# A change to a kernel

A Trainium2 kernel in raw Bass. Each change is traced through the code before it is run; then its result is given, and at the end why.

## The inputs

The reference program's inputs, by name, type and shape:

~~~text
x: float32 [16, 128, 256]
ctx_2048: float32 [16, 128, 256]
mask_BxSxS2_ff0: float32 [16, 128, 128]
g_xattn: float32 [4]
g_ffn: float32 [4]
L0_xattn_Wq: float32 [512, 256]
L0_xattn_Wk: float32 [256, 64]
L0_xattn_Wv: float32 [256, 64]
L0_xattn_Wsk: float32 [256, 64]
L0_xattn_Wsv: float32 [256, 64]
L0_xattn_Wo: float32 [256, 256]
L0_ffn_router_w: float32 [8, 256]
L0_ffn_w1: float32 [8, 256, 128]
L0_ffn_w2: float32 [8, 256, 128]
L0_ffn_w3: float32 [8, 128, 256]
L1_xattn_gamma: float32 []
L1_ffn_gate_w: float32 [8, 256]
L1_ffn_expert_w: float32 [8, 256, 256]
L1_ffn_expert_b: float32 [8, 256]
L2_xattn_wq: float32 [256, 256]
L2_xattn_bq: float32 [256]
L2_xattn_wk: float32 [256, 256]
L2_xattn_bk: float32 [256]
L2_xattn_wv: float32 [256, 256]
L2_xattn_bv: float32 [256]
L2_xattn_wo: float32 [256, 256]
L2_xattn_bo: float32 [256]
L2_ffn_factors: float32 [8, 256, 256]
L2_ffn_bias: float32 [256]
L3_ffn_w12: float32 [8, 256, 256]
L3_ffn_w3: float32 [8, 256, 128]
L3_ffn_router_w: float32 [8, 256]
L3_ffn_expert_bias: float32 [8]
L3_ffn_sw1: float32 [1024, 256]
L3_ffn_sw2: float32 [1024, 256]
L3_ffn_sw3: float32 [256, 1024]
~~~

## The kernel

This version passes the check below. Parts that the changes do not touch are left out, as marked.

~~~python
import numpy as np
from contextlib import ExitStack
import concourse.bass as bass
from concourse import mybir
F32 = mybir.dt.float32
BF16 = mybir.dt.bfloat16
F32R = mybir.dt.float32r
U32 = mybir.dt.uint32
I32 = mybir.dt.int32
ALU = mybir.AluOpType
ACT = mybir.ActivationFunctionType
AX = mybir.AxisListType
NB = 16
T = 128
C = 256
NC = C // 128
# ... lines 17 to 40 left out
    def __init__(self, sem, per, credit=0, base=0):
        self.sem, self.per, self.credit = sem, per, base + credit
        self.given = credit
    def at(self, item, k):
        return item * self.per + (k + self.credit)
def bass_program(nc, a, out, n_stages=8):
    ctx = ExitStack()
    with ctx:
# ... lines 49 to 55 left out
        def bank(n, k=1):
            return psum[:, 512 * n:512 * (n + k)]
# ... lines 58 to 72 left out
        xn = sb("xn", [128, 2, 2, C])
# ... lines 74 to 89 left out
        PT = sb("PT", [128, 12 * 512])
# ... lines 91 to 93 left out
        ctxT = sb("ctxT", [128, 2, NC, T])
# ... lines 95 to 175 left out
        qpad = sb("qpad", [128, 16, 32])
# ... lines 177 to 191 left out
        def over(at, name, shape, dt=F32):
            return nc.alloc_sbuf_tensor_at(name, shape, dt, offset=at)
        W7 = 12288
        w7h = over(arena_at, "w7h", [128, W7], F32R)
        w7l = over(early, "w7l", [128, W7], F32R)
# ... lines 197 to 206 left out
        W7C = W7 // NB
        w7_raw01 = over(parts_at, "w7_raw", [128, 2, W7C])
        w7_raw2 = over(ebias_at, "w7_raw2", [128, W7C])
        cnat_more = over(cparts_at, "cnat_more", [128, 2, C])
        ctx_rows = [cnat[:, 0], cnat[:, 1], cnat_more[:, 0], cnat_more[:, 1]]
        w7_raw = [w7_raw01[:, 0], w7_raw01[:, 1], w7_raw2[:], PT[:, 4096:4096 + W7C]]
# ... lines 213 to 296 left out
        def stage_flags(s, names, n_items=NB):
            for n, per, credit in names:
                count = NB // 2 if n[-1] in "01" else NB if (n, per, credit) in LN else n_items
                if (n, credit) not in shared:
                    shared[n, credit] = [sem(n + (f"_{credit}" if credit else "")), 0]
                entry = shared[n, credit]
                f[s, n] = Flag(entry[0], per, credit, entry[1])
                entry[1] += per * count
        given = set()
        def give(eng, keys):
            for key in keys:
                fl = f.get(key)
                if fl and fl.given and (key[1], fl.given) not in given:
                    given.add((key[1], fl.given))
                    eng.sem_inc(fl.sem, fl.given)
        LN = [("stats", 1, 0), ("mv", 1, 0), ("veps", 1, 0), ("rstd", 1, 0), ("xn", 1, 0)]
        stage_flags(0, [
            ("ctx_loaded0", 16, 0), ("ctx_loaded1", 16, 0),
            ("stats", 1, 0), ("mv", 1, 0), ("veps", 1, 0), ("rstd", 1, 0), ("xn", 1, 0), ("xnT_psum", 1, 0), ("xnT", 1, 0),
            ("qkv_psum", 1, 0), ("qkv", 2, 0), ("qparts", 4, 0), ("kparts", 4, 0), ("placed", len(VALUE_ROWS), 0),
            ("kT_psum", 1, 0), ("qT_psum", 2, 0), ("qkT", 3, 0),
            ("sq", 5, 0), ("mx", 5, 0), ("mparts", 4, 0), ("mxT_psum", 1, 0), ("mxT", 1, 0),
            ("st", 4, 0), ("p", 4, 0), ("pv", 1, 0), ("pvc", 1, 0), ("pvT", 1, 0), ("rden", 1, 0), ("on", 1, 0), ("oT_psum", 1, 0), ("oT", 1, 0), ("y", 1, 0)])
        UP_RING, DISTANCE = 4, 3
        def ff_flags(s):
            names = LN + [("xnT_psum", 1, 0), ("xnT", 1, 0), ("y", {3: 4, 5: 1, 7: 8}[s], 4 if s == 7 else 0),
                          ("acc", {3: 17, 5: 1, 7: 1}[s], {3: 8, 5: 2, 7: 2}[s])]
            if s == 5:
                names += [("bias", 4, 0)]
            else:
                names += [("lg_psum", 1, 0), ("lg", 1, 1), ("xnTh", 1, 0), ("xnTl", 1, 0)]
            if s == 3:
                names += [("route", 7, 0), ("tanh", 1, 0), ("mparts", 4, 0), ("mxT_psum", 1, 0), ("mxT", 1, 0), ("pv", 1, 0)]
            if s == 7:
                names += [(n, 8, 0) for n in ("hh", "hl", "up", "silu")] + [("h", 8, UP_RING)]
            stage_flags(s, names, NB // 2)
        STEPS_R = 13
        def per_tile(name, per=1):
            return Flag(sem(name), per)
        fr_stats, fr_mv, fr_rstd, fr_xn = per_tile("fr_stats"), per_tile("fr_mv"), per_tile("fr_rstd", 3), per_tile("fr_xn")
        fr_xT_psum, fr_xT, fr_lg_psum, fr_lg = per_tile("fr_xT_psum"), per_tile("fr_xT"), per_tile("fr_lg_psum"), per_tile("fr_lg")
        route = per_tile("fr_route", STEPS_R)
        th_ready, place_psum = per_tile("th_ready"), per_tile("place_psum")
        count_psum, table_ready, zeroed = sem("count_psum"), sem("table_ready"), sem("zeroed")
        scattered = [sem(f"scattered{k}") for k in range(4)]
        gathered = [sem(f"gathered{k}") for k in range(4)]
        combined, summed, weighed = per_tile("combined"), per_tile("summed"), per_tile("weighed", 2)
        xt_in = [sem(f"xt_in{k}") for k in range(8)]
        y_out = [sem(f"y_out{k}") for k in range(3)]
        R7 = Flag(route.sem, 18, 0, STEPS_R * (NB // 2))
        th7, place7 = Flag(th_ready.sem, 1, 0, NB // 2), Flag(place_psum.sem, 1, 0, NB // 2)
        r7_stats, r7_mv, r7_rstd, r7_xn = (Flag(fl.sem, n, 0, NB * fl.per) for fl, n in ((fr_stats, 2), (fr_mv, 2), (fr_rstd, 4), (fr_xn, 2)))
        r7_xT_psum, r7_xT, r7_lg_psum, r7_lg = (Flag(fl.sem, 1, 0, NB) for fl in (fr_xT_psum, fr_xT, fr_lg_psum, fr_lg))
        combined7, summed7 = Flag(combined.sem, 1, 0, NB), Flag(summed.sem, 1, 0, NB)
        tile_flags = ["xT_psum", "xT", "xTl", "up", "silu", "uh", "qT_psum", "hh", "hl", "pvT", "pvc"]
        stage_flags(1, [(n, 1, 0) for n in tile_flags], N_TILES)
        tile_flags7 = ["xT_psum", "xT", "qT_psum", "q_psum", "k_psum", "pvc", "pvT", "mxT_psum", "oT", "oT_psum", "on"]
        stage_flags(2, LN + [("parts", 4, 0), ("q_stored0", 16, 0), ("q_stored1", 16, 0), ("v_loaded0", 16, 0), ("v_loaded1", 16, 0), ("v", 1, 0),
                             ("sq", 4, 0), ("mx", 4, 0), ("mparts", 4, 0), ("mxT_psum", 1, 0), ("mxT", 2, 0), ("st", 8, 0), ("p", 8, 0),
                             ("pv", 1, 0), ("rden", 1, 0), ("on", 1, 0)])
        sel2_in = sem("sel2_in")
        k_in2, q_in2 = ([sem(f"{n}_in2_{u}") for u in range(3)] for n in "kq")
        ff_flags(3)
        stage_flags(4, LN + [("ctx_loaded0", 16, 0), ("ctx_loaded1", 16, 0), ("msk_loaded0", 32, 0), ("msk_loaded1", 32, 0), ("msk", 2, 0), ("quant", 6, 0), ("xT_psum", 1, 0), ("xT", 1, 0), ("q_psum", 1, 0), ("k_psum", 1, 0),
                             ("qdve", 3, 0), ("k", 2, 0), ("qT_psum", 1, 0), ("qT", 1, 0), ("sq", 1, 0), ("mx", 2, 0), ("mparts", 4, 0),
# ... lines 362 to 368 stand in the diff
            def __init__(self, st, base, names, weights, buffers):
                self.st, self.base = st, base
                (self.t_psum, self.t_high, self.t_low, self.u_psum, self.u_silu, self.u_h, self.h_psum, self.h_high, self.h_low,
                 self.d_psum, self.d_out) = (f[st, n] for n in names)
                self.wh, self.wl = weights
                self.xt, self.xTh, self.xTl, self.silt, self.ht, self.hTh, self.hTl, self.yt = buffers
            def loaded(self, j):
                return 16 * (j // 8 + 1 + (self.base and (N_TILES - j % 8 + 7) // 8))
            def stored(self, n):
                return 16 * (n + self.base * (N_TILES // 3))
        L1 = TileLoop(1, 0, tile_flags, (w1h, w1l), (xt, xTh, xTl, silt, ht, hTh1, hTl1, yt))
        L7 = TileLoop(8, 1, tile_flags7, (w7h, w7l), (xt7, xTh7, xTl7, silt7, ht7, hTh7, hTl7, yt7))
        ends[0] = (x_done.sem, NB)
        ends[1] = (L1.d_out.sem, L1.d_out.at(N_TILES, 0))
        for s in (3, 5, 7):
            fl = f[s, "acc"]
            ends[s] = (fl.sem, fl.at(NB // 2, 0))
        for n, s in enumerate((2, 4, 6)):
            ends[s] = (x_done.sem, NB * (n + 2))
        block = ctx.enter_context(nc.Block())
        def plain(eng):
            eng.sem_inc(waited, 1)
        def s0_sp_first(sp):
            for b in range(2):
                sp.dma_start(ctxT[:, b], a["ctxT"][:, b]).then_inc(f[0, f"ctx_loaded{b}"].sem, 16)
        def s0_sp(sp):
            F = lambda n: f[0, n]
            def load(b, s):
                sp.dma_start(ctxT[:, s], a["ctxT"][:, b]).then_inc(F(f"ctx_loaded{s}").sem, 16)
            def clear(q, half):
                if q > 0 or half > 0:
                    sp.wait_ge(zeroed, 32 * q + 16 * half)
                else:
                    sp.wait_ge(zero_ready, 2)
                e = TOP_E // 2
                if q < NB:
                    rows = xs[0:TOP_E * REGION].rearrange("(e q p) d -> q p e d", e=TOP_E, p=T)[q]
                else:
                    rows = xs[TOP_E * REGION:].rearrange("(e p) d -> p e d", p=T)
                sp.dma_start(rows[:, e * half:e * (half + 1)], qpad[:, 0:8].rearrange("p h w -> p (h w)").unsqueeze(1).to_broadcast([T, e, C])).then_inc(zeroed, 16)
            def weights(k):
                m = 10240 // W13_PIECES
                sp.dma_start(arena[:, m * k:m * (k + 1)], a["w13"][:, m * k:m * (k + 1)]).then_inc(w_loaded[1], 16)
            def behind(b, k):
                sp.wait_ge(F("mx").sem, F("mx").at(b, k))
            for n in range(NB):
                sp.wait_ge(F("qkv_psum").sem, F("qkv_psum").at(n, 1))
                if n < NB - 2:
                    load(n + 2, n % 2)
                if n >= 1:
# ... lines 419 to 486 left out
        def front_route(dve, q, k, gate):
# ... lines 488 to 502 left out
            elif k == 2:
                o = V.tensor_tensor(dl[:], v8[:, :, 1:2], v8[:, :, 0:1], ALU.subtract)
# ... lines 505 to 548 left out
        def front_table(dve, k, counts, base):
# ... lines 550 to 559 left out
            elif k == 2:
                o = V.tensor_scalar(n, n_tiles[:, 3], MAGIC, float(T), ALU.subtract, ALU.mult)
# ... lines 562 to 577 left out
        def result_rows(dve, k, base):
# ... lines 579 to 582 left out
            if k == 0:
                o = V.tensor_tensor(shift, upto, n, ALU.subtract)
            elif k == 1:
                o = V.tensor_tensor(n_tiles[:, 3], shift, region0, ALU.subtract)
# ... lines 587 to 598 left out
        def unit_low(dve, e):
            k = slice(UNIT * e, UNIT * (e + 1))
            dve.wait_ge(w1_high, e + 1)
            nc.vector.tensor_tensor(w1l[:, k], arena[:, k], w1h[:, k].bitcast(F32), ALU.subtract).then_inc(w1_low, 1)
# ... lines 603 to 636 left out
        def ln_stats(s, dve, b, slot, i4):
            F = lambda n: f[s, n]
            nc.vector.bn_stats(stats[:, i4], x[:, b]).then_inc(F("stats").sem, 1)
            dve.wait_ge(F("stats").sem, F("stats").at(b, 1))
            plain(dve)
            nc.vector.bn_aggr(mv[:, i4], stats[:, i4]).then_inc(F("mv").sem, 1)
        def ln_apply(s, dve, b, i4, out_):
            F = lambda n: f[s, n]
            dve.wait_ge(F("rstd").sem, F("rstd").at(b, 1))
            nc.vector.tensor_scalar(out_, x[:, b], mv[:, i4, 0:1], rstd[:, i4], ALU.subtract, ALU.mult).then_inc(F("xn").sem, 1)
        def rstd_step(st, pool):
            F = lambda n: f[st, n]
            def rs(b, s):
                pool.wait_ge(F("mv").sem, F("mv").at(b, 1))
                plain(pool)
                nc.gpsimd.tensor_scalar(veps[:, s], mv[:, s, 1:2], EPS_LN, None, ALU.add).then_inc(F("veps").sem, 1)
                pool.wait_ge(F("veps").sem, F("veps").at(b, 1))
                nc.gpsimd.tensor_tensor(rstd[:, s], veps[:, s], minus_half[:], ALU.pow).then_inc(F("rstd").sem, 1)
            return rs
        def pool_stage(st, pool):
            rs = rstd_step(st, pool)
            step = 4 if st % 2 else 2
            with pool.Fori(0, NB // step) as i:
                for u in range(step):
                    rs(i * step + u, u)
        def split3(V, eng, src, dst, res, fl, item, k0=0):
            if V is nc.gpsimd:
                plain(eng)
            V.tensor_copy(dst(0), src).then_inc(fl.sem, 1)
            eng.wait_ge(fl.sem, fl.at(item, k0 + 1))
            V.tensor_tensor(res, src, dst(0), ALU.subtract).then_inc(fl.sem, 1)
            eng.wait_ge(fl.sem, fl.at(item, k0 + 2))
            if V is nc.gpsimd:
                plain(eng)
            V.tensor_copy(dst(1), res).then_inc(fl.sem, 1)
            eng.wait_ge(fl.sem, fl.at(item, k0 + 3))
            V.tensor_tensor(dst(2), res, dst(1), ALU.subtract).then_inc(fl.sem, 1)
        def pipeline(eng, first, body, last, ahead=1, n_items=NB):
# ... lines 675 to 677 left out
            with eng.Fori(0, loops) as i:
# ... lines 679 to 684 left out
        def s0_turns(eng, body):
# ... lines 686 to 689 left out
        def s0_dve(dve):
# ... lines 691 to 702 left out
            def q_rest(n, s):
                wait("qparts", n, 1)
                V.tensor_tensor(rv, q_view(s), qp(s, 0, 1).rearrange("p h o d -> p h (o d)"), ALU.subtract).then_inc(F("qparts").sem, 1)
            def q_low(n, s):
# ... lines 707 to 709 left out
                V.tensor_tensor(qp(s, 5, 1).rearrange("p h o d -> p h (o d)"), rv, qp(s, 1, 1).rearrange("p h o d -> p h (o d)"), ALU.subtract).then_inc(F("qparts").sem, 1)
# ... lines 711 to 731 left out
            def body(i, s, half_i):
# ... lines 733 to 747 left out
                if among(m):
# ... lines 749 to 751 left out
                    ln_stats(0, dve, m, None, s)
# ... lines 753 to 762 left out
                if among(m):
                    ln_apply(0, dve, m, s, xn[:, s, 0])
# ... lines 765 to 855 left out
        def s0_pe(pe):
# ... lines 857 to 862 left out
            def transpose_xn(m, s):
                wait("xn", m, 1)
                if known(m):
                    wait("qkv", m - 1, 2)
                for c in range(NC):
                    t = nc.tensor.transpose(bank(0)[:, 128 * c:128 * (c + 1)], xn[:, s, 0, 128 * c:128 * (c + 1)], ident[:])
                t.then_inc(F("xnT_psum").sem, 1)
            def project(m, s, turn):
                wait(f"ctx_loaded{s}", turn, 16)
# ... lines 872 to 874 left out
                for c in range(NC):
                    t = MM(bank(0)[:, 0:384], ctxT[:, s, c], w0c[:, c], start=False, stop=(c == NC - 1), skip_group_check=True)
# ... lines 877 to 891 left out
            def scores(b, s, k):
# ... lines 893 to 898 left out
                for e in range(2):
                    h = slice(64 * e, 64 * e + 64)
                    MM(bank(4 + e)[:, 0:m * w].rearrange("p (u w) -> p u w", w=w), ohq0[h], mskq[h, mk:mk + w].unsqueeze(1).to_broadcast([64, m, w]), start=True, stop=False, skip_group_check=True)
                for u, (qb, j) in enumerate(fill):
                    k0 = QUERY_WINDOWS[qb][0]
                    for e in range(2):
                        h = slice(64 * e, 64 * e + 64)
                        t = MM(bank(4 + e)[:, u * w:(u + 1) * w], qTs[s][h, j, qb].rearrange("p g q -> p (g q)"), kTs[s][h, j, k0:k0 + w], start=False, stop=True, skip_group_check=True)
                t.then_inc(F("sq").sem, 1)
            def key_scores(p, s, r):
# ... lines 909 to 912 left out
                for pieces in groups:
                    for j in range(4):
                        for r0, m, qb, k0 in pieces:
                            for e in range(2):
                                h = slice(64 * e, 64 * e + 64)
                                o = 128 * (4 * r + j) + r0
                                MM(bank(6 + e)[r0:r0 + m, 128 * j:128 * (j + 1)], ext0[h, o:o + m], mxq0[h, qb], start=(j == 0), stop=False, skip_group_check=True)
                    for j in range(4):
                        for r0, m, qb, k0 in pieces:
                            for e in range(2):
                                h = slice(64 * e, 64 * e + 64)
# ... lines 924 to 1016 left out
        def s0_pool(pool):
            F = lambda n: f[0, n]
            P = nc.gpsimd
            rs = rstd_step(0, pool)
# ... lines 1021 to 1023 left out
            def k_split(n, s):
# ... lines 1025 to 1033 left out
                P.tensor_tensor(kr, kf, kp(0), ALU.subtract).then_inc(S.sem, 1)
# ... lines 1035 to 1038 left out
                P.tensor_tensor(kp(4), kr, kp(3), ALU.subtract).then_inc(S.sem, 1)
# ... lines 1040 to 1053 left out
            def body(i, s, half_i):
# ... lines 1055 to 1057 left out
                if among(m):
                    rs(m, s)
# ... lines 1060 to 1071 left out
        def stage_over(eng, s):
            if s > 0:
                eng.wait_ge(*ends[s - 1])
        MAGIC = 1.5 * 2 ** 23
        def quant(dve, src, dst, sc, tmp, fl, item, k0, amax_done=False):
# ... lines 1077 to 1089 left out
            V.tensor_scalar(dst, tmp, MAGIC, None, ALU.subtract).then_inc(fl.sem, 1)
# ... lines 1091 to 1093 left out
        def s4_weight_quant(dve, i):
# ... lines 1095 to 1113 left out
            elif k == 5:
                t = V.tensor_scalar(dst, tmp, MAGIC, None, ALU.subtract)
# ... lines 1116 to 1152 left out
        def ff_apply(st, dve, p, s):
            for u in range(2):
                ln_apply(st, dve, 2 * p + u, 2 * s + u, xn[:, s, u])
        def ff_front_pe(st, pe, p, s):
            F = lambda n: f[st, n]
            pe.wait_ge(F("xn").sem, F("xn").at(2 * p + 1, 1))
            for c in range(NC):
                for u in range(2):
                    t = nc.tensor.transpose(bank(0)[:, 256 * c + 128 * u:256 * c + 128 * (u + 1)], xn[:, s, u, 128 * c:128 * (c + 1)], ident[:])
# ... lines 1162 to 1180 left out
        def router_step(st, dve, p, s, k):
# ... lines 1182 to 1205 left out
            elif name == "index":
# ... lines 1207 to 1209 left out
                if st != 7:
                    t = V.tensor_tensor(dl[:], v8[:, :, 1:2], v8[:, :, 0:1], ALU.subtract)
# ... lines 1212 to 1236 left out
        def low_x(st, dve, b, s):
            F = lambda n: f[st, n]
            dve.wait_ge(F("xnTh").sem, F("xnTh").at(b, 1))
            nc.vector.tensor_tensor(xnTl[:, s], xnT[:, s], xnTh[:, s].bitcast(F32), ALU.subtract).then_inc(F("xnTl").sem, 1)
# ... lines 1241 to 1268 left out
        def pair_xn(n):
            return xnD[:, n] if n < HALF else xn[:, n % 2]
# ... lines 1271 to 1274 left out
        def pair_apply(dve, n):
            for u in range(2):
                ln_apply(7, dve, 2 * n + u, 2 * pair_slot(n) + u, pair_xn(n)[:, u])
        def pair_rstd(pool, n):
            rs = rstd_step(7, pool)
            for u in range(2):
                rs(2 * n + u, 2 * pair_slot(n) + u)
        def pair_transpose(pe, n):
            F = lambda k: f[7, k]
            pe.wait_ge(F("xn").sem, F("xn").at(2 * n + 1, 1))
# ... lines 1285 to 1454 left out
        def s7_pe(pe):
# ... lines 1456 to 1458 left out
            def up(b, j):
                pe.wait_ge(F("h").sem, F("h").at(b, j - UP_RING + 1))
                for v in range(2):
                    o = bank(2 + j % UP_RING)[:, 256 * v:256 * (v + 1)]
                    for c in range(NC):
                        k = UP + 512 * j + 256 * c + 128 * v
                        wh, wl = w7h[:, k:k + 128], w7l[:, k:k + 128]
# ... lines 1466 to 1469 left out
            def down(b, i):
# ... lines 1471 to 1474 left out
                wh, wl = w7h[:, k:k + C], w7l[:, k:k + C]
# ... lines 1476 to 1542 left out
        def s7_dve(dve):
# ... lines 1544 to 1549 left out
            def low(b, i):
                dve.wait_ge(F("hh").sem, F("hh").at(b, i + 1))
                V.tensor_tensor(hTl[:, i % 4], hTf[:, i % 4], hTh[:, i % 4].bitcast(F32), ALU.subtract).then_inc(F("hl").sem, 1)
# ... lines 1553 to 1603 left out
        def s7_pool(pool):
            pair_rstd(pool, 1)
            way_rstd(pool, 4)
            way_rstd(pool, 5)
            pair_rstd(pool, 2)
# ... lines 1609 to 1612 left out
            pair_rstd(pool, 3)
            group_scatter(pool, 1, range(4), SCATTER_AT[1])
            group_scatter(pool, 2, range(4), SCATTER_AT[2])
            pair_rstd(pool, 4)
# ... lines 1617 to 1620 left out
            for t in range(NB):
                if t in (1, 7, 12):
                    pair_rstd(pool, {1: 5, 7: 6, 12: 7}[t])
                gather(pool, t, got7, combined7)
        def tiles_sp(sp, L):
            def load(j):
                if j < N_TILES:
                    sl = j % 8
                    if j >= 8:
                        sp.wait_ge(L.t_psum.sem, L.t_psum.at(j - 8, 1))
                    row = sp.value_load(table[0:1, 0, j:j + 1], min_val=0, max_val=TOP_E * REGION + (TOP_E - 1) * T)
                    sp.dma_start(L.xt[:, sl], xs[bass.ds(row, T)]).then_inc(xt_in[sl], 16)
# ... lines 1633 to 1638 left out
            for j in range(6):
                load(j)
            if L.st == 1:
                sp.dma_start(wq_n, a["w4n"].rearrange("p (w o c) -> p w o c", w=2, o=2)).then_inc(w_loaded[4], 16)
            for j in range(N_TILES):
                load(j + 6)
# ... lines 1645 to 1737 left out
        def tiles_dve(dve, L):
            V = nc.vector
            def low(j):
                if j < N_TILES:
                    dve.wait_ge(L.t_high.sem, L.t_high.at(j, 1))
                    V.tensor_tensor(L.xTl[:, j % 2], bank(j % 2)[:, 0:256].rearrange("p (c t) -> p c t", c=NC), L.xTh[:, j % 2].bitcast(F32), ALU.subtract).then_inc(L.t_low.sem, 1)
# ... lines 1744 to 1751 left out
            for j in range(N_TILES + 1):
# ... lines 1753 to 1755 left out
                if 0 <= j - 1:
                    dve.wait_ge(L.h_high.sem, L.h_high.at(j - 1, 1))
                    V.tensor_tensor(L.hTl[:, (j - 1) % 2], bank(4 + (j - 1) % 2)[:, 0:128], L.hTh[:, (j - 1) % 2].bitcast(F32), ALU.subtract).then_inc(L.h_low.sem, 1)
# ... lines 1759 to 1761 left out
                if L.st == 1 and n_stages > 4 and 10 <= j < 10 + 28:
# ... lines 1763 to 1838 left out
        def s3_pool(pool):
            F = lambda n: f[3, n]
            P = nc.gpsimd
            rs = rstd_step(3, pool)
            def weight_parts(n, s):
# ... lines 1844 to 1850 left out
                P.tensor_tensor(cwr[:], two, cwp[:, s, :, 0], ALU.subtract).then_inc(M.sem, 1)
# ... lines 1852 to 1856 left out
                P.tensor_tensor(cwp[:, s, :, 6:9], bc(cwr[:].unsqueeze(2), [128, 2, 3, TOP_E]), cwp[:, s, :, 3:6], ALU.subtract).then_inc(M.sem, 1)
            def deviations(n):
                for u in range(2):
                    rs(2 * n + u, 2 * (n % 2) + u)
# ... lines 1861 to 1866 left out
            if n_stages > 4:
                rs4 = rstd_step(4, pool)
                for b in range(2):
                    rs4(b, b)
        def quantise_x(dve, b, s):
            dve.wait_ge(f[4, "xn"].sem, f[4, "xn"].at(b, 1))
            quant(dve, xn[:, s, 0], qx[:], qsc[:, s], qt_f[:], f[4, "quant"], b, 0)
        def s3_dve(dve):
            F = lambda n: f[3, n]
            def split_weights(j):
                dve.wait_ge(w3_high, j + 1)
                cols = slice(512 * j, 512 * (j + 1))
                nc.vector.tensor_tensor(w3l[:, :, cols], w3e[:, :, cols], w3h[:, :, cols].bitcast(F32), ALU.subtract).then_inc(w3_low, 1)
# ... lines 1880 to 1890 left out
            def body(b):
# ... lines 1892 to 1895 left out
                for j in range(4):
# ... lines 1897 to 1919 left out
                    elif n_stages > 4:
                        if j == 0:
                            ln_stats(4, dve, 0, None, 0)
                            ln_stats(4, dve, 1, None, 1)
                        if j == 1:
                            nc.vector.tensor_scalar(fb[:], fb[:], float(8.0 ** 0.5) / 128.0, None, ALU.mult)
                            nc.vector.tensor_copy(ident_r[:], ident[:]).then_inc(prep_w.sem, 1)
                            ln_apply(4, dve, 0, 0, xn[:, 0, 0])
                            ln_apply(4, dve, 1, 1, xn[:, 1, 0])
# ... lines 1929 to 2004 left out
        def normalise(V, eng, n, s):
            fl = f[2, "rstd"]
            eng.wait_ge(fl.sem, fl.at(n, 1))
            if V is nc.gpsimd:
                plain(eng)
            V.tensor_scalar(xn[:, s, 0], x[:, n], mv[:, s, 0:1], rstd[:, s], ALU.subtract, ALU.mult).then_inc(f[2, "xn"].sem, 1)
        def operands(V, eng, n, s):
            fl, stored = f[2, "xn"], f[2, f"q_stored{s}"]
            eng.wait_ge(fl.sem, fl.at(n, 1))
            if n >= 2:
                eng.wait_ge(stored.sem, stored.at(n // 2 - 1, 16))
            split3(V, eng, xn[:, s, 0], lambda r: xparts[:, s, r], xres[:], f[2, "parts"], n)
        def s2_pool(pool):
            F = lambda n: f[2, n]
            P = nc.gpsimd
            rs = rstd_step(2, pool)
# ... lines 2021 to 2033 left out
            def body(i, s):
# ... lines 2035 to 2046 left out
                if inside(n):
                    rs(n, 1 - s)
# ... lines 2049 to 2057 left out
        def s2_dve(dve):
# ... lines 2059 to 2076 left out
            def body(i, s):
# ... lines 2078 to 2081 left out
                if inside(n):
                    if n >= 2:
                        wait("xn", n - 2, 1)
                    combine(dve, n)
                    dve.wait_ge(combined.sem, combined.at(n, 1))
                    ln_stats(2, dve, n, None, 1 - s)
# ... lines 2088 to 2100 left out
            if n_stages > 4:
# ... lines 2102 to 2195 left out
        def s4_sp(sp):
            F = lambda n: f[4, n]
            def load(b, s):
                sp.dma_start(ctxT[:, s], a["ctxT"][:, b]).then_inc(F(f"ctx_loaded{s}").sem, 16)
                sp.dma_start(msk[:, s, 0], a["mask"][:, b]).then_inc(F(f"msk_loaded{s}").sem, 16)
                sp.dma_start(msk[:, s, 1], a["maskT"][:, b]).then_inc(F(f"msk_loaded{s}").sem, 16)
            load(0, 0)
            load(1, 1)
            with sp.Fori(0, NB // 2 - 1) as i:
                for u in range(2):
# ... lines 2206 to 2208 left out
                    load(i * 2 + (u + 2), u)
        def turns(eng, first, body, last):
# ... lines 2211 to 2216 left out
            with eng.Fori(0, NB // 2 - 2) as i:
# ... lines 2218 to 2223 left out
        def s4_pool(pool):
            F = lambda n: f[4, n]
            P = nc.gpsimd
            rs = rstd_step(4, pool)
            def split(b, s, turn, wait=True):
# ... lines 2229 to 2235 left out
                P.tensor_tensor(mskp[:, s, :, 1], msk[:, s], mskp[:, s, :, 0].bitcast(F32), ALU.subtract).then_inc(F("msk").sem, 1)
# ... lines 2237 to 2254 left out
            def body(pp, p, b, n, m, s, turn):
                if m is not None:
                    rs(m, s)
# ... lines 2258 to 2266 left out
                if isinstance(b, int) and b == NB - 2 and n_stages > 5:
                    rs5 = rstd_step(5, pool)
# ... lines 2269 to 2272 left out
        def s5_pool(pool):
            F = lambda n: f[5, n]
            rs = rstd_step(5, pool)
            for b in range(2, NB // 2):
                for u in range(2):
                    rs(2 * b + u, 2 * (b % 2) + u)
        def s4_dve(dve):
# ... lines 2280 to 2283 left out
            def scale(b, s):
# ... lines 2285 to 2289 left out
                for e in range(2):
                    t = V.tensor_tensor(qpad[:].rearrange("p (g e r) w -> p g e r w", e=2, r=4)[:, :, e, :, 16 * e:16 * e + 16],
# ... lines 2292 to 2312 left out
            def body(pp, p, b, n, m, s, turn):
                if m is not None:
                    ln_stats(4, dve, m, None, s)
# ... lines 2316 to 2324 left out
                if m is not None:
                    ln_apply(4, dve, m, s, xn[:, s, 0])
                if isinstance(b, int) and b == NB - 1 and n_stages > 5:
# ... lines 2328 to 2334 left out
                if isinstance(b, int) and b == NB - 2 and n_stages > 5:
# ... lines 2336 to 2349 left out
        def s4_act(act):
# ... lines 2351 to 2391 left out
            def last():
                copy_o(NB - 2)
                if n_stages > 5:
# ... lines 2395 to 2398 left out
        def s4_pe(pe):
# ... lines 2400 to 2408 left out
            def project_values(b, s, turn):
                wait(f"ctx_loaded{s}", turn, 16)
                for c in range(2):
                    MM(bank(1)[:, C:2 * C], ctxT[:, s, c], wvT[:, c], start=(c == 0), stop=(c == 1))
            def project_keys(s):
                for g in range(2):
                    for c in range(2):
                        t = MM(bank(2)[:, 128 * g:128 * (g + 1)], wkT[:, c, g], ctxT[:, s, c], start=(c == 0), stop=(c == 1))
# ... lines 2417 to 2422 left out
            def transpose_q(b):
                wait("qdve", b, 3)
                qv = qpad[:].rearrange("p h d -> p (h d)")
# ... lines 2426 to 2467 left out
                if n is not None:
                    project_values(n, 1 - s, turn + s)
                wait("msk", b, 2)
                wait("p", b, -1)
                add_mask(s, 0, 0)
                if pp is not None:
                    transpose_o(pp)
                wait("p", b, 0)
                add_mask(s, 0, 1)
                if pp is not None:
                    output(pp)
                wait("k", b, 2)
                wait("qT", b, 1)
                for g in range(4):
                    for r in range(4):
                        t = MM(bank(4 + r)[:, 128 * g:128 * (g + 1)], qT4[32 * r:32 * r + 32, s, g], kT4[32 * r:32 * r + 32, s, g // 2], start=False, stop=True, skip_group_check=True)
                t.then_inc(F("sq").sem, 1)
                if p is not None:
                    values(p, 1 - s)
                if n is not None:
                    transpose_x(n)
                    project_keys(1 - s)
                    project(n)
                for k in range(2):
                    wait("mx", b, k + 1)
                    add_mask(s, 1, k)
                wait("mparts", b, 4)
                plain(pe)
                nc.tensor.transpose(bank(0).bitcast(BF16)[0:48, 0:128], mxp4[:].rearrange("p r h -> p (r h)"), identb[:]).then_inc(F("mxT_psum").sem, 1)
                if p is not None:
                    transpose_values(p)
                wait("mxT", b, 1)
                for r in range(4):
                    for g in range(4):
                        MM(bank(4 + r)[:, 128 * g:128 * (g + 1)], sel4[:, 4 * r + g], mxq4[:], start=False, stop=False, skip_group_check=True)
                if n is not None:
                    transpose_q(n)
                for g in range(4):
                    for r in range(4):
                        t = MM(bank(4 + r)[:, 128 * g:128 * (g + 1)], kT4[32 * r:32 * r + 32, s, g // 2], qT4[32 * r:32 * r + 32, s, g], start=False, stop=True, skip_group_check=True)
                t.then_inc(F("st").sem, 1)
            def last():
                if n_stages > 5:
                    ff_front_pe(5, pe, 0, 0)
                transpose_o(NB - 2)
                output(NB - 2)
                values(NB - 1, 1)
                transpose_values(NB - 1)
                transpose_o(NB - 1)
                output(NB - 1)
# ... lines 2518 to 2523 stand in the diff
            return f[6, RAW_SLOTS[b % 4]]
# ... lines 2525 to 2531 stand in the diff
                sp.dma_start(w7_raw[b % 4], a["w7"][:, b * W7C:(b + 1) * W7C]).then_inc(raw_in(b).sem, 16)
            for b in range(2):
                load(b)
                load_rows(b)
                load_w(b)
            sp.wait_ge(fsum_ready, 8)
# ... lines 2538 to 2573 stand in the diff
                    dve.wait_ge(x_done.sem, 3 * NB + 2)
                    pair_stats(dve, 0)
        def s6_act(act):
            F = lambda n: f[6, n]
            for b in range(NB):
                act.wait_ge(F("s_psum").sem, F("s_psum").at(b, 1))
                nc.scalar.activation(sgm[:, b % 2], bank(2 + b % 2).rearrange("p (n m) -> p n m", n=2), ACT.Sigmoid, scale=float(T) ** -0.5).then_inc(F("s").sem, 1)
                act.wait_ge(raw_in(b).sem, raw_in(b).at(b // 4, 16))
                nc.scalar.copy(w7h[:, b * W7C:(b + 1) * W7C], w7_raw[b % 4]).then_inc(F("w7_high").sem, 1)
        def s6_pe(pe):
            F = lambda n: f[6, n]
            MM = nc.tensor.matmul
            def scores(b):
                pe.wait_ge(F("xn").sem, F("xn").at(b, 1))
                pe.wait_ge(rows_in(b).sem, rows_in(b).at(b // 4, 16))
                for n in range(2):
                    t = MM(bank(2 + b % 2)[:, C * n:C * (n + 1)], xn[:, b % 2, 0, 128 * n:128 * (n + 1)], ctx_rows[b % 4], start=True, stop=True)
                t.then_inc(F("s_psum").sem, 1)
            scores(0)
            for b in range(NB):
                if b + 1 < NB:
# ... lines 2595 to 2605 stand in the diff
        c_in = [sem("c_in0"), sem("c_in1")]
        c_parts = Flag(sem("c_parts"), 4)
        c_out = [sem("c_out0"), sem("c_out1")]
        def ctx_split(pool, fetch):
            def one(b, u, turn):
                first = isinstance(b, int) and b < 2
                last = isinstance(b, int) and b >= NB - 2
                pool.wait_ge(c_in[u], turn * 16 + 16)
                plain(pool)
                if not first:
                    pool.wait_ge(c_out[u], turn * 16)
                split3(nc.gpsimd, pool, cnat[:, u], lambda n: cparts[:, u, n], cres[:], c_parts, b)
                pool.wait_ge(c_parts.sem, c_parts.at(b, 4))
                pool.dma_start(kscr[b].rearrange("r p n -> p r n"), cparts[:, u]).then_inc(c_out[u], 16)
                if not last:
                    fetch(b + 2, u)
            return one
        @block.sync
        def _(sp):
            sp.dma_start(x[:, 0:2], a["x"][:, 0:2]).then_inc(loaded_x[0], 16)
            for t, name in ((w0x, "w0x"), (w0c, "w0c")):
                sp.dma_start(t, a[name]).then_inc(loaded_c, 16)
            s0_sp_first(sp)
            sp.wait_ge(loaded_c, LOADS_0)
            sp.dma_start(ext0[:, 0:2400], a["ext0"].bitcast(BF16)).then_inc(loaded_s0, 16)
            sp.dma_start(w0o, a["w0o"]).then_inc(loaded_s0, 16)
            sp.dma_start(x[:, 2:NB], a["x"][:, 2:NB]).then_inc(loaded_x[1], 16)
            sp.dma_start(tri[:], a["tri"].bitcast(BF16)).then_inc(loaded_route, 16)
            for t, name in ((steer, "steer"), (wr, "wr"), (iota8, "iota8")):
                sp.dma_start(t[:], a[name]).then_inc(loaded_route, 16)
            for t, name in ((sbias, "sbias"), (bkc, "bkc"), (fb, "fb")):
                sp.dma_start(t[:], a[name]).then_inc(loaded_later, 16)
            sp.dma_start(rows4[:, 0:3], a["rows4"]).then_inc(loaded_later, 16)
            sp.dma_start(eb_n[:], a["eb"]).then_inc(eb_in, 16)
            s0_sp(sp)
            if n_stages > 1:
                tiles_sp(sp, L1)
            if n_stages > 2:
                s2_sp(sp)
                sp.dma_start(wkT, a["wkT"]).then_inc(w_loaded[3], 16)
                sp.dma_start(wvT, a["wvT"]).then_inc(w_loaded[3], 16)
                sp.dma_start(sel4, a["sel4"].bitcast(BF16)).then_inc(w_loaded[3], 16)
            if n_stages > 3:
                stage_over(sp, 3)
                sp.dma_start(factors, a["w5"]).then_inc(w_loaded[5], 16)
            if n_stages > 4:
                sp.wait_ge(f[3, "y"].sem, f[3, "y"].at(NB // 2 - 2, 4))
                s4_sp(sp)
                stage_over(sp, 5)
            if n_stages > 6:
                s6_sp(sp)
            if n_stages > 7:
                tiles_sp(sp, L7)
            done = sem("stored")
            for q in range(4):
                if n_stages == 8:
                    sp.wait_ge(f[7, "acc"].sem, f[7, "acc"].at(2 * q + 2, 0))
                    sp.wait_ge(combined7.sem, combined7.at(4 * q + 3, 1))
                else:
                    sp.wait_ge(*ends[n_stages - 1])
# ... lines 2666 to 2668 left out
        def _(act):
# ... lines 2670 to 2682 left out
            for s, prog in enumerate((None, lambda: tiles_act(act, L1), lambda: s2_act(act), lambda: s3_act(act), lambda: s4_act(act),
                                      lambda: s5_act(act), lambda: s6_act(act), lambda: s7_act(act))):
                if 0 < s < n_stages:
# ... lines 2686 to 2693 left out
        def _(dve):
# ... lines 2695 to 2697 left out
            V.memset(qpad[:], 0.0)
# ... lines 2699 to 2713 left out
            V.tensor_copy(identb[:], ident[:])
            dve.wait_ge(gates_ready, 1)
            V.tensor_scalar(half[:, 0], gates[:], 0.5, None, ALU.mult)
            V.tensor_scalar(half[:, 1], gates[:], -0.5, None, ALU.mult)
            V.tensor_scalar(gs5[:], gates[:, 6:7], float(8.0 ** -0.5), None, ALU.mult)
            V.tensor_tensor(gg[:], gates[:, 1:2], gates[:, 8:9], ALU.mult).then_inc(G.sem, 1)
            dve.wait_ge(G.sem, 1)
            s0_dve(dve)
            if n_stages > 1:
                stage_over(dve, 1)
                dve.wait_ge(loaded_later, LOADS_1)
                tiles_dve(dve, L1)
            if n_stages > 2:
                stage_over(dve, 2)
                s2_dve(dve)
            if n_stages > 3:
                stage_over(dve, 3)
                s3_dve(dve)
            if n_stages > 4:
                stage_over(dve, 4)
                dve.wait_ge(G.sem, 2)
                dve.wait_ge(v4_ready, 2)
                s4_dve(dve)
            if n_stages > 5:
                stage_over(dve, 5)
                s5_dve(dve)
            if n_stages > 6:
                stage_over(dve, 6)
                s6_dve(dve)
            if n_stages > 7:
                stage_over(dve, 7)
                s7_dve(dve)
        @block.gpsimd
        def _(pool):
            P = nc.gpsimd
            P.memset(v0[:, 1], 0.0).then_inc(zero_ready, 1)
            pool.wait_ge(zero_ready, 2)
            P.memset(ebias[:].bitcast(F32), 0.0).then_inc(eb_split.sem, 1)
            def fetch(b, u):
                pool.dma_start(cnat[:, u], a["ctx"][:, b]).then_inc(c_in[u], 16)
            def bias_split():
                pool.wait_ge(eb_in, 16)
                split3(P, pool, eb_n[:], lambda r: eb_p[:, r], eb_r[:], eb_split, 0)
                pool.wait_ge(eb_split.sem, 5)
                pool.dma_start(escr.rearrange("r (p n) -> p r n", p=128), eb_p[:]).then_inc(eb_out, 16)
            def bias_rows():
                pool.wait_ge(eb_out, 16)
                for r in range(9):
                    pool.dma_start(ebias[8 * r:8 * r + 8, 0:C], escr[r % 3].rearrange("(e n) -> e n", e=TOP_E)).then_inc(eb_loaded, 16)
            s0_pool(pool)
# ... lines 2764 to 2771 stand in the diff
                    s1_pool(pool, ctx_split(pool, fetch), bias_split, bias_rows)
                elif s == 2:
                    s2_pool(pool)
                elif s == 3:
                    s3_pool(pool)
                elif s == 7:
                    s7_pool(pool)
                elif s == 4:
# ... lines 2780 to 2785 stand in the diff
                    nc.gpsimd.memset(v4, 0.0).then_inc(v4_ready, 1)
                    pool.wait_ge(v4_ready, 1)
                    nc.gpsimd.memset(v4[:, :, :, 16:17], 1.0).then_inc(v4_ready, 1)
        @block.tensor
        def _(pe):
            pe.wait_ge(loaded_c, LOADS_0)
            pe.wait_ge(prep_w.sem, 1)
            give(pe, [(7, "y")])
            s0_pe(pe)
            for s, prog in enumerate((None, lambda: tiles_pe(pe, L1), lambda: (s4_weights_pe(pe) if n_stages > 4 else None, s2_pe(pe)), lambda: s3_pe(pe), lambda: s4_pe(pe),
                                      lambda: s5_pe(pe), lambda: s6_pe(pe), lambda: s7_pe(pe))):
                if 0 < s < n_stages:
                    if s == 5:
                        pe.wait_ge(f[4, "fin"].sem, f[4, "fin"].at(NB - 1, 1))
                    elif s != 4:
                        stage_over(pe, s)
                    if s in (1, 3):
                        pe.wait_ge(w_loaded[1], 16 * W13_PIECES)
                        pe.wait_ge(loaded_later, LOADS_1)
                        pe.wait_ge(loaded_route, LOADS_R)
                    if s == 3:
                        pe.wait_ge(eb_loaded, 144)
                    if s == 4:
                        pe.wait_ge(w_loaded[3], 48)
                    if s == 5:
                        pe.wait_ge(fsum_ready, 8)
                    if s == 7:
                        pe.wait_ge(f[6, "w7_low"].sem, NB)
                    prog()
LOADS_0 = 16 * (2 + 2 + 4)
LOADS_1 = 16 * 4
LOADS_R = 16 * 4
W13_PIECES = 16
def layouts(inp):
    def bf16(v):
        u = np.ascontiguousarray(v, np.float32).view(np.uint32).astype(np.uint64)
        return ((u + 0x7FFF + ((u >> 16) & 1)) >> 16).astype(np.uint16)
    def back(bits):
        return (bits.astype(np.uint32) << 16).view(np.float32)
    def chunks(w):
        return np.ascontiguousarray(w.reshape(NC, 128, -1).transpose(1, 0, 2))
    d = {}
    d["x"] = np.ascontiguousarray(inp["x"].transpose(1, 0, 2))
    d["ctxT"] = np.ascontiguousarray(inp["ctx_2048"].reshape(NB, T, NC, 128).transpose(3, 0, 2, 1))
    d["ident"] = np.eye(128, dtype=np.float32)
    g = np.concatenate([inp["g_xattn"], inp["g_ffn"], inp["L1_xattn_gamma"].reshape(1)])
    d["gates"] = np.ascontiguousarray(np.broadcast_to(g, (128, 9)))
    wq = inp["L0_xattn_Wq"].reshape(2 * C, HK0, G0, D0).transpose(0, 2, 1, 3).reshape(2 * C, C)
    d["w0x"] = chunks(np.concatenate([wq[C:], inp["L0_xattn_Wk"], inp["L0_xattn_Wv"]], 1))
# ... lines 2835 to 2918 left out
~~~

## The check

Each version is built for the chip and then run in the instruction-level simulator with its race detector on. The run must end, and the outputs must be finite and agree with the reference within bounds. A version can fail by a data race, a semaphore race, a deadlock, NaN or inf, wrong values, a read of memory that it has not written, or a refusal by the build. The simulator fills memory that was never written with NaN and refuses most reads of bytes that still belong to an earlier tile.

## Change 1, to the kernel above

~~~diff
--- before.py
+++ after.py
@@ -362,7 +362,7 @@
                              ("mxT_psum", 1, 0), ("mxT", 1, 0), ("st", 1, 0), ("p", 2, 2), ("pv", 1, 0), ("pvc", 1, 0), ("pvT", 1, 0), ("rden", 1, 0), ("on", 1, 0),
                              ("oquant", 6, 0), ("oT_psum", 1, 0), ("oT", 1, 0), ("y", 1, 0), ("fin", 2, 0)])
         ff_flags(5)
-        stage_flags(6, LN + [("w7_raw0", 16, 0), ("w7_raw1", 16, 0), ("msk_loaded0", 16, 0), ("msk_loaded1", 16, 0), ("q_stored0", 16, 0), ("q_stored1", 16, 0), ("w7_high", 1, 0), ("w7_low", 1, 0), ("ctx_loaded0", 16, 0), ("ctx_loaded1", 16, 0), ("rows_loaded0", 16, 0), ("rows_loaded1", 16, 0), ("s_psum", 1, 0), ("s", 1, 0), ("y", 1, 0)])
+        stage_flags(6, LN + [("w7_raw0", 16, 0), ("w7_raw1", 16, 0), ("msk_loaded0", 16, 0), ("msk_loaded1", 16, 0), ("q_stored0", 16, 0), ("q_stored1", 16, 0), ("w7_high", 1, 0), ("w7_low", 1, 0), ("ctx_loaded0", 16, 0), ("ctx_loaded1", 16, 0), ("v_loaded0", 16, 0), ("v_loaded1", 16, 0), ("rows_loaded0", 16, 0), ("rows_loaded1", 16, 0), ("s_psum", 1, 0), ("s", 1, 0), ("y", 1, 0)])
         ff_flags(7)
         stage_flags(8, [(n, 1, 0) for n in tile_flags7], N_TILES)
         class TileLoop:
@@ -2518,6 +2518,11 @@
             turns(pe, first, body, last)
         RAW_SLOTS = ("w7_raw0", "w7_raw1", "msk_loaded0", "msk_loaded1")
         ROW_SLOTS = ("rows_loaded0", "rows_loaded1", "q_stored0", "q_stored1")
+        CTX_SLOTS = ("ctx_loaded0", "ctx_loaded1", "v_loaded0", "v_loaded1")
+        ctx_more = qpad[:].rearrange("p h w -> p (h w)").rearrange("p (s c t) -> p s c t", s=2, c=NC)
+        ctx_cols = [ctxT[:, 0], ctxT[:, 1], ctx_more[:, 0], ctx_more[:, 1]]
+        def cols_in(b):
+            return f[6, CTX_SLOTS[b % 4]]
         def rows_in(b):
             return f[6, ROW_SLOTS[b % 4]]
         def raw_in(b):
@@ -2525,7 +2530,7 @@
         def s6_sp(sp):
             F = lambda n: f[6, n]
             def load(b):
-                sp.dma_start(ctxT[:, b % 2], a["ctxT"][:, b]).then_inc(F(f"ctx_loaded{b % 2}").sem, 16)
+                sp.dma_start(ctx_cols[b % 4], a["ctxT"][:, b]).then_inc(cols_in(b).sem, 16)
             def load_rows(b):
                 sp.dma_start(ctx_rows[b % 4], a["ctx"][:, b]).then_inc(rows_in(b).sem, 16)
             def load_w(b):
@@ -2538,36 +2543,52 @@
             for b in range(2, 4):
                 load_rows(b)
                 load_w(b)
+                load(b)
             stage_over(sp, 6)
-            for b in range(NB - 2):
-                if b < NB - 4:
-                    sp.wait_ge(F("s_psum").sem, F("s_psum").at(b, 1))
-                    load_rows(b + 4)
-                    sp.wait_ge(F("w7_low").sem, F("w7_low").at(b, 1))
-                    load_w(b + 4)
+            for b in range(NB - 4):
+                sp.wait_ge(F("s_psum").sem, F("s_psum").at(b, 1))
+                load_rows(b + 4)
                 sp.wait_ge(F("y").sem, F("y").at(b, 1))
-                load(b + 2)
+                load(b + 4)
+                sp.wait_ge(F("w7_low").sem, F("w7_low").at(b, 1))
+                load_w(b + 4)
         sgm = PT[:, 5120:6144].rearrange("p (s n m) -> p s n m", s=2, n=2)
+        def w7_rest(V, eng, b):
+            w = slice(b * W7C, (b + 1) * W7C)
+            eng.wait_ge(f[6, "w7_high"].sem, f[6, "w7_high"].at(b, 1))
+            if b > 0:
+                eng.wait_ge(f[6, "w7_low"].sem, f[6, "w7_low"].at(b - 1, 1))
+            V.tensor_tensor(w7l[:, w], w7_raw[b % 4], w7h[:, w].bitcast(F32), ALU.subtract).then_inc(f[6, "w7_low"].sem, 1)
+        def s6_pool(pool):
+            rs = rstd_step(6, pool)
+            for b in range(4):
+                rs(b, b)
+            for b in range(NB):
+                if b + 4 < NB:
+                    rs(b + 4, b % 4)
+                if n_stages > 7 and b == NB - 2:
+                    pair_rstd(pool, 0)
+                if b % 2:
+                    w7_rest(nc.gpsimd, pool, b)
         def s6_dve(dve):
             F = lambda n: f[6, n]
             def apply(b):
-                ln_apply(6, dve, b, b % 2, xn[:, b % 2, 0])
-            for b in range(2):
+                ln_apply(6, dve, b, b % 4, xn[:, b % 2, 0])
+            for b in range(3):
                 ln_stats(6, dve, b, None, b)
             apply(0)
-            ln_stats(6, dve, 2, None, 0)
+            ln_stats(6, dve, 3, None, 3)
             apply(1)
             for b in range(NB):
                 if b < NB - 2:
                     dve.wait_ge(F("s_psum").sem, F("s_psum").at(b, 1))
                     apply(b + 2)
-                if b < NB - 3:
-                    ln_stats(6, dve, b + 3, None, (b + 3) % 2)
+                if b < NB - 4:
+                    ln_stats(6, dve, b + 4, None, b % 4)
                 if n_stages > 7 and b == NB - 2:
                     pair_apply(dve, 0)
-                w = slice(b * W7C, (b + 1) * W7C)
-                dve.wait_ge(F("w7_high").sem, F("w7_high").at(b, 1))
-                nc.vector.tensor_tensor(w7l[:, w], w7_raw[b % 4], w7h[:, w].bitcast(F32), ALU.subtract).then_inc(F("w7_low").sem, 1)
+                if b % 2 == 0:
+                    w7_rest(nc.vector, dve, b)
                 dve.wait_ge(F("y").sem, F("y").at(b, 1))
                 nc.vector.scalar_tensor_tensor(x[:, b], bank(4 + b % 2)[:, 0:C], gates[:, 3:4], x[:, b], ALU.mult, ALU.add).then_inc(x_done.sem, 1)
                 if n_stages > 7 and b == NB - 3:
@@ -2595,11 +2616,11 @@
                     scores(b + 1)
                 elif n_stages > 7:
                     pair_transpose(pe, 0)
-                pe.wait_ge(F(f"ctx_loaded{b % 2}").sem, F(f"ctx_loaded{b % 2}").at(b // 2, 16))
+                pe.wait_ge(cols_in(b).sem, cols_in(b).at(b // 4, 16))
                 pe.wait_ge(F("s").sem, F("s").at(b, 1))
                 pe.wait_ge(x_done.sem, b + (3 * NB - 1))
                 for n in range(2):
-                    t = MM(bank(4 + b % 2)[:, 0:C], ctxT[:, b % 2, n], sgm[:, b % 2, n], start=(n == 0), stop=(n == 1))
+                    t = MM(bank(4 + b % 2)[:, 0:C], ctx_cols[b % 4][:, n], sgm[:, b % 2, n], start=(n == 0), stop=(n == 1))
                 t.then_inc(F("y").sem, 1)
             if n_stages > 7:
                 pair_logits(pe, 0)
@@ -2764,8 +2785,6 @@
             fetch(0, 0)
             fetch(1, 1)
             for s in range(1, n_stages):
-                if s == 7:
-                    pair_rstd(pool, 0)
                 if s != 4:
                     stage_over(pool, s)
                 if s == 1:
@@ -2780,6 +2799,8 @@
                     s4_pool(pool)
                 elif s == 5:
                     s5_pool(pool)
+                elif s == 6:
+                    s6_pool(pool)
                 else:
                     pool_stage(s, pool)
                 if s == 3:
~~~

### Trace

1. The hunks, in order.
- Stage 6 flags: adds `v_loaded0` and `v_loaded1`, per 16, both shared with stage 2.
- Slots: `CTX_SLOTS`, `ctx_more` (a view of `qpad`), `ctx_cols` and `cols_in`. The ctxT ring grows from 2 slots to 4.
- `s6_sp`: `load` targets `ctx_cols[b % 4]`. Tiles 2 and 3 load early, the loop runs `NB - 4` trips, and the order of its loads changes.
- `w7_rest`: writes `w7l` from DVE (even b) or Pool (odd b), incrementing `w7_low`.
- `s6_pool`: replaces `pool_stage(6)` and now holds `pair_rstd(pool, 0)`.
- `s6_dve`: statistics run four ahead in slots `b % 4`.
- `s6_pe`: reads `ctx_cols[b % 4]` and waits on `cols_in(b)` at `b // 4`.
- Pool block: the old `pair_rstd` call goes and `s == 6` dispatches to `s6_pool`.

2. Flags. `count` is `NB // 2` = 8 for names ending in 0 or 1, so stage 2 reserves 8*16 = 128 on each `v_loaded` and stage 6 starts from base 128. Does stage 2 really make 128? Its increments are left out; the declaration reserves one load per item, eight items per slot. No printed line contradicts 128. In stage 6, `v_loaded0` serves b = 2, 6, 10, 14, with waits at 144, 160, 176, 192. `ctx_loaded0` serves 0, 4, 8, 12 and ends 64 above its base. No later stage names either flag, so the unused reservation is harmless.

3. Shape of the new slots. `qpad` is `[128, 16, 32]`, 512 elements per partition. `(s c t)` with s=2, c=2, t=128 is 512. `ctx_more[:, 0]` is [128, 2, 128], the same as `ctxT[:, 0]`, and both tensors come from `sb` with the default dtype. `[:, n]` gives a [128, 128] stationary operand. Legal, and no space is added.

4. Who else touches `qpad`? DVE zeroes it at the start, it is the zero source of the stage 0 `clear` DMAs, and stage 4 writes it in `scale` and reads it in `transpose_q`. `load(2)` and `load(3)` run in `s6_sp` before `stage_over(sp, 6)`, so stage 5 may still be running. Before `s6_sp`, though, SP runs `stage_over(sp, 5)`, which waits `x_done` at 3*16 = 48. The 48th increment follows stage 4's `y(15)`. PE issued `transpose_q(15)` in the body of b=14, long before `output(15)`, and matmuls complete in program order. The DVE writes precede it through `qdve`. The printed stage 5 lines use no `qpad`; an alias laid over it would be in lines left out. The access closes on printed code.

5. Ring reuse for the ctx columns. For b=0: SP waits `y(0)`, then `load(4)` writes slot 0. PE increments `y` on the last matmul reading slot 0. Middle, b=7: `load(11)` into slot 3 after `y(7)`. Last, b=11: `load(15)` into slot 3 after `y(11)`. Trips 12 to 15 need no load. Could two loads share a semaphore in flight? `load(4)` follows `y(0)`, and PE waited the full count of `load(0)` before `y(0)`. No partial counts mix.

6. Rows and raw weights. `load_rows(b + 4)` still follows `s_psum(b)`. `load_w(b + 4)` follows `w7_low(b)`, by which both readers of `w7_raw[b % 4]` are finished: `w7_rest` first waits `w7_high(b)`, ACT's copy, and then reads the slot itself. Moving the `y(b)` wait ahead of it delays `load_w` only, since `y(b)` needs tiles no later than b+1.

7. `w7_low` has two incrementing engines. Can a wait be met by the wrong one? b=0 on DVE gives 1. Pool b=1 waits for 1, then gives 2. DVE b=2 waits for 2. Pool b=15 waits for 15 and gives 16. Each increment is chained behind the previous completion, so value b+1 always means all tiles up to b. PE's stage 7 wait for NB = 16 keeps its meaning.

8. Pool's new operand legality. `w7_raw`, `w7h` and `w7l` are all in SBUF, and Pool already runs `P.tensor_tensor(mskp[:, s, :, 1], msk[:, s], mskp[:, s, :, 0].bitcast(F32), ...)` in the same form. No PSUM is involved. In `rs` and `split3`, `plain(pool)` precedes the Pool `tensor_scalar` and `tensor_copy`, while the pow `tensor_tensor` in `rs` goes directly behind its wait, as the new one does. Pool's first write to `w7l`, b=1, follows `w7_low(0)` from DVE and `w7_high(1)` from ACT, so earlier uses of the `early` region by those engines are ordered too. Pool reads no bytes written by another Q7 core.

9. Statistics slots. Stage 3 already uses indices 0 to 3, so four fit. DVE prologue: stats 0, 1, 2, apply 0, stats 3, apply 1. Does `mv[:, 0]` for item 4 overwrite something live? At b=0 DVE waits `s_psum(0)`, which follows `xn(0)`, which follows `rstd(0)`, which follows Pool's read of `mv` slot 0. Pool rewrites `rstd` slot 0 only after `mv(4)`, later than apply(0)'s completion. At b=7: stats 11 use slot 3 after `s_psum(7)`, so apply(7) is finished. Last, b=11: stats 15, slot 3, same form. `veps` closes by the same chain, its reader being the pow before `rstd(b)`.

10. `xn[:, b % 2]`: apply(b+2) still waits `s_psum(b)`. Unchanged.

11. Deadlock, prologue: Pool `rs(0)` needs `mv(0)`, produced at once. DVE apply(0) needs `rstd(0)`. Pool `rs(3)` needs stats 3, issued after apply(0). Loop b=0: DVE apply(2) has `rstd(2)` from the prologue, and stats 4 release Pool's `rs(4)`. b=1: Pool `rs(5)` needs DVE trip 1, which comes after DVE's `w7_rest(0)` and `y(0)`. Pool `w7_rest(1)` then needs `w7_high(1)`; ACT reaches it after sigmoid 1. DVE trip 2 waits `w7_low(1)`, and Pool's trip 1 needs nothing from DVE past its stats 5. In a middle trip b=8, apply(10) needs `rstd(10)` from Pool trip 6, which sits behind `w7_rest(5)`; that needs `w7_low(4)` and `w7_high(5)`, both from earlier trips. No cycle.

12. The tail with stage 7. DVE trip 13 waits `y(13)` and then runs `pair_stats(dve, 0)`. Pool does `w7_rest(13)` first, then at b=14 `pair_rstd` waits those `mv` values. DVE trip 14: `pair_apply` waits `rstd`, then `w7_rest(14)` waits `w7_low(13)`, already given. Pool 15 waits `w7_low(14)`. PE's `pair_transpose` at b=15 waits `xn`. `y(13)` depends on `w7_low` only through `raw_in` for ACT's copies up to 12, hence `w7_low(8)`. No cycle. `pair_slot` is left out, but any slot of 0 to 3 is free if a wait inside `pair_stats`, also left out, covers apply(15), which was issued in trip 13; Pool's `rs(15)` precedes that apply.

13. Shared `rstd` and `veps` counts: `rs(15)` is issued at b=11, before `pair_rstd` at b=14, so base values for stage 7 hold. The removed call at `s == 7` is replaced exactly once. `stage_over(pool, 7)` still precedes `s7_pool`.

14. Weighing. Everything printed closes. The riskiest new access is the DMA into `qpad` during stage 5, closed by `stage_over(sp, 5)`. Next is the shared `w7_low`, closed by the wait on `at(b - 1, 1)`. What stays unseen is a possible alias over `qpad` and stage 2's exact `v_loaded` count. The forecast is a pass.

Verdict before the run: it passes the check (chance of passing: 85 in 100).

### Result

The version passed the check.

## Why change 1 passed

A near version deadlocked:

~~~text
DeadlockException: Deadlock detected!
simulate(): machine quiescent with 18 timeline(s) still parked — deadlock:
  Core 0: DVE waits for PL, PL waits for DVE.
  The program has branches, so an instruction said to be still to come may never run.
  Core 0: DVE is stuck at I-7493 (TensorScalarPtr, kernel.py:646): rstd (Sem131) is 96 and must be >= 97. PL I-11174 (TensorTensor, kernel.py:654) would add 1, but comes
~~~

From that version to this one:

~~~diff
--- before.py
+++ after.py
@@ -2567,4 +2567,6 @@
                 if b + 4 < NB:
                     rs(b + 4, b % 4)
+                if n_stages > 7 and b == NB - 2:
+                    pair_rstd(pool, 0)
                 if b % 2:
                     w7_rest(nc.gpsimd, pool, b)
@@ -2784,6 +2786,4 @@
             fetch(1, 1)
             for s in range(1, n_stages):
-                if s == 7:
-                    pair_rstd(pool, 0)
                 if s != 4:
                     stage_over(pool, s)
~~~

The tight place is the tail of stage 6, where DVE and Pool wait for each other through `rstd` and `w7_low`. At b = 14 DVE issues `pair_apply(dve, 0)` before `w7_rest(nc.vector, dve, b)`. At b = 15 Pool's `w7_rest` waits `at(b - 1, 1)`, the increment made by DVE's `w7_rest` of 14. So Pool must give the two `rstd` values of the first stage 7 pair before its `w7_rest` of 15. The line `if n_stages > 7 and b == NB - 2: pair_rstd(pool, 0)` does that. Its inputs come from `pair_stats(dve, 0)` in DVE's trip 13, and Pool's `w7_rest` of 13 waits only for `w7_high` of 13 and `w7_low` of 12.

The near version called `pair_rstd(pool, 0)` at `s == 7`, after the whole of `s6_pool`. DVE then waited for `rstd` in `pair_apply`, with `w7_rest` of 14 behind it, while Pool likely stood in `w7_rest` of 15.

The message fits: stages 0, 2, 3, 4, 5 and 6 add 16 each, so `rstd` (Sem131) is 96, and I-7493 needs 97, the first of stage 7. PL I-11174 would add it but comes later on Pool. The message says "DVE waits for PL, PL waits for DVE"; the Pool wait is not printed. The deciding rule comes from the code: each engine's stream stops at an unmet wait.

On a chip. No chip run of this version is shown, and a pass in the simulator leaves that open.

The trace in hindsight. The forecast was right. Step 12 decided it: it put `pair_rstd` at b = 14, ahead of "Pool 15 waits `w7_low(14)`", and found no cycle. One claim there is false: "`y(13)` depends on `w7_low` only through `raw_in` for ACT's copies up to 12, hence `w7_low(8)`". PE issues `scores(14)` before `y(13)`; that needs `apply(14)` in DVE's trip 12, behind `w7_rest(10)`, which waits `w7_low(9)`. The conclusion stands, since `w7_low(9)` is Pool's own earlier work. The value 96 in the message confirms step 13's base for stage 7. The pass settles, for the simulator, the doubts about a `qpad` alias and the `v_loaded` counts. Steps 2, 4 and 12 rested partly on left-out lines: stage 2's loads, possible aliases and `pair_slot`.

To carry over. When a block's work is divided between two engines by a chain of alternating waits, check that anything the other engine needs mid-chain is issued before the chain link that depends on that engine; here `pair_rstd` had to precede Pool's last `w7_rest`.
